# A change to a kernel

A Trainium2 kernel in raw Bass. Each change is traced through the code before it is run; then its result is given, and at the end why.

## The inputs

The reference program's inputs, by name, type and shape:

~~~text
L0_attn_hidden_states: float32 [2, 512, 512]
L0_attn_qkv_w: float32 [512, 1536]
L0_attn_qkv_b: float32 [1536]
L0_attn_out_w: float32 [512, 512]
L0_attn_out_b: float32 [512]
L0_ffn_W_gate: float32 [1376, 512]
L0_ffn_W_up: float32 [1376, 512]
L0_ffn_W_down: float32 [512, 1376]
L1_attn_Win: float32 [64, 512]
L1_attn_bin: float32 [64]
L1_attn_ln1_w: float32 [4, 64]
L1_attn_ln1_b: float32 [4, 64]
L1_attn_phz_re: float32 [4, 64]
L1_attn_phz_im: float32 [4, 64]
L1_attn_lc_re: float32 [4, 64]
L1_attn_lc_im: float32 [4, 64]
L1_attn_sc_lin: float32 [4, 64]
L1_attn_ln2_w: float32 [4, 64]
L1_attn_ln2_b: float32 [4, 64]
L1_attn_W1: float32 [4, 256, 64]
L1_attn_b1: float32 [4, 256]
L1_attn_W2: float32 [4, 64, 256]
L1_attn_b2: float32 [4, 64]
L1_attn_lnl_w: float32 [64]
L1_attn_lnl_b: float32 [64]
L1_attn_Wout: float32 [512, 64]
L1_attn_bout: float32 [512]
L1_ffn_w_gate: float32 [8, 170, 64]
L1_ffn_w_up: float32 [8, 170, 64]
L1_ffn_w_down: float32 [8, 64, 170]
~~~

## The kernel

This version passes the check below. Parts that the changes do not touch are left out, as marked.

~~~python
import numpy as np
import concourse.bass as bass
from concourse import mybir
f32 = mybir.dt.float32
f32r = mybir.dt.float32r
bf16 = mybir.dt.bfloat16
ALU = mybir.AluOpType
ACT = mybir.ActivationFunctionType
AX = mybir.AxisListType
P = 128
B, S, E, H = 2, 512, 512, 32
D = E // H
NT = S // P
KC = E // P
FC = 11
GROUPS = 8
ROWS = 48
HEAD_ROWS = ROWS + 2
PAIRS = 16
EPS = 1e-5
MASK_L, MASK_R = 652.0, -408.0
DEPTH, C1, F1 = 4, 64, 256
OCT, H8 = 8, 170
HID1 = OCT * H8
def oct_signs():
    s = np.zeros((8, 8, 8), np.float32)
    s[0, 0, 0] = 1.0
    for i in range(1, 8):
        s[0, i, i] = s[i, 0, i] = 1.0
        s[i, i, 0] = -1.0
    for a, b, c in [(1, 2, 3), (1, 4, 5), (1, 7, 6), (2, 4, 6), (2, 5, 7), (3, 4, 7), (3, 6, 5)]:
        for x, y, z in ((a, b, c), (b, c, a), (c, a, b)):
            s[x, y, z], s[y, x, z] = 1.0, -1.0
    return np.array([[s[i ^ k, i, k] for k in range(8)] for i in range(8)], np.float32)
A_TILES = [[(0, 3, 0)], [(0, 2, 0), (0, 0, 384)], [(0, 1, 0), (1, 1, 256)], [(1, 3, 0)], [(1, 2, 0), (1, 0, 384)]]
B_TILES = [[(0, 0, 0)], [(0, 1, 0), (0, 3, 384)], [(0, 2, 0), (1, 2, 256)], [(1, 0, 0)], [(1, 1, 0), (1, 3, 384)]]
PARTS = 5
TASKS = PARTS * GROUPS
LAG = 5
SCORE_SLOTS = TASKS + LAG
SLOTS = SCORE_SLOTS + FC + 1
U_DOWN, U_OUT = 34, 45
UNITS = U_OUT + KC
Q_UNIT, K_UNIT, V_UNIT = (0, 8, 12, 18), (1, 9, 13, 19), 2
FFN_UNIT = [6, 7, 10, 11, 14, 15, 16, 17] + list(range(20, 34))
IN_FRONT = 3 * KC
FILL = 6
TRIPLES = (U_DOWN - FILL) * KC
JOBS = U_DOWN - KC
QK_OF = {**{u: (0, c) for c, u in enumerate(Q_UNIT)}, **{u: (1, c) for c, u in enumerate(K_UNIT)}}
FFN_OF = {u: w for w, u in enumerate(FFN_UNIT)}
COPIED = [u for u in sorted(QK_OF) if u >= FILL]
def job(u):
    return u if u < V_UNIT else u - KC
LAST_DOWN = SCORE_SLOTS + FC
NORM_STATS, NORM_ROWS, NORM_TURN = SCORE_SLOTS + 3, SCORE_SLOTS + 5, SCORE_SLOTS + 7
def block_at(i, kt):
    return next((x, c) for x, blocks in enumerate(B_TILES) for i0, kt0, c in blocks if (i0, kt0) == (i, kt))
def triple_slot(k):
    return max(-1, (k - IN_FRONT) * SCORE_SLOTS // (TRIPLES - IN_FRONT))
def triples_in(s):
    return [k for k in range(TRIPLES) if triple_slot(k) == s]
def units_after(s):
    return [FILL + k // KC for k in triples_in(s - 1) if k % KC == KC - 1]
def unit_slot(u):
    return triple_slot(KC * (u - FILL) + KC - 1) if u >= FILL else -1
def raw_in_slot(s):
    return [u for u in range(RAW_HEAD, U_DOWN + RAW) if max(0, unit_slot(min(u - 9, U_DOWN - 1)) + 1) == s]
def split_in_slot(s):
    return [u for u in range(FILL, U_DOWN + SPLIT) if (unit_slot(u - SPLIT) + 1 + (u >= U_DOWN) if u - SPLIT >= FILL else 0) == s]
def rest_in_slot(s):
    return [u for u in sorted(QK_OF) if u >= FILL and unit_slot(u) + 4 == s]
def written_in(s):
    return [u for u in sorted(QK_OF) if u >= FILL and unit_slot(u) + 5 == s]
def read_in(s):
    return next((g for g in range(1, GROUPS) if (1 if g == 1 else max(PARTS * g - 5, unit_slot(K_UNIT[g // 2]) + 7)) == s), None)
def down_in(s):
    f = s - (SCORE_SLOTS + 1)
    return f if 0 <= f < FC else None
def parted_in(s):
    early = {SCORE_SLOTS - 5: 0, SCORE_SLOTS - 3: 1}
    f = down_in(s + 2)
    return early.get(s, f if f is not None and f >= 2 else None)
def context_in(s):
    return {LAST_DOWN - 1: (0, 1), LAST_DOWN: (2, 3)}.get(s, ())
def score_in(s):
    return divmod(s, PARTS) if s < TASKS else None
def prob_in(s):
    return divmod(s - LAG, PARTS) if 0 <= s - LAG < TASKS else None
def max_in(s):
    g, x = divmod(s, PARTS)
    j = {3: 2 * g, 0: 2 * g - 1}.get(x, -1)
    return j if 0 <= j < PAIRS else None
def pv_in(s):
    g, kt = divmod(s - 11, PARTS)
    return (g, kt) if s >= 11 and g < GROUPS and kt <= NT else None
def ctx_in(s):
    return (s - 16) // PARTS if s >= 16 and (s - 16) % PARTS == 0 and (s - 16) // PARTS < GROUPS else None
def turns_in(s):
    return {NORM_TURN: (0, 1), NORM_TURN + 1: (2, 3)}.get(s, ())
def turn_order():
    at = {}
    for s in range(SLOTS):
        if ctx_in(s) is not None:
            at["ctx", ctx_in(s)] = len(at)
        if max_in(s) is not None:
            at["max", max_in(s)] = len(at)
        for kc in turns_in(s):
            at["xn", kc] = len(at)
        for kc in context_in(s):
            at["ctxf", kc] = len(at)
    return at
TURN = turn_order()
TURNS = len(TURN)
def turn_banks():
    banks = list(range(KC))
    for b in range(B):
        banks += [x % 2 if kind in ("xn", "ctxf") else 0 for kind, x in TURN]
    banks += [2 * (kc % 2) for kc in range(KC)]
    return [(k, banks[:n].count(k)) for n, k in enumerate(banks)]
TURN_BANK = turn_banks()
HI_BY_ACT = FILL + 3
RAW_HEAD = 12
RAW, SPLIT = 4, 5
WARM = 10
COPIES = (50, 49)
def copies_in(b, s):
    at = [9 + 36 * n // COPIES[b] for n in range(COPIES[b])]
    return at.count(s)
X_OUT, X_BACK = (24, 25, 26, 27), (32, 33, 34, 35)
W_GATE, W_UP, W_DOWN = range(3)
FLAT = OCT * H8 * C1 // P
HCOLS = FC * P
SIGN = oct_signs()
PRE, ENTRY = 4, [("norm", 5), ("prep", 2), ("rows", 3), ("turn", 0, 1), ("turn", 1, 1), ("turn", 2, 1), ("turn", 3, 2), ("proj", 2)]
LAYER = [("var", 0, 3), ("spread", 0, 2), ("scan", 0, 4), ("unturn", 0, 3), ("conv", 0, 2),
         ("var", 1, 3), ("spread", 1, 1), ("mlp", 1, 0, 1), ("mlp", 1, 1, 1), ("mlpout", 1, 2)]
MORE = {("unturn", 2), ("unturn", 4), ("var", 5)}
LAST = [("var", 2 * DEPTH, 3), ("spread", 2 * DEPTH, 2), ("last", 0, 2), ("last", 1, 2), ("last", 2, 2), ("last", 3, 0)]
def items1():
    out = []
    for b in range(B):
        out += [("hid", b, f, m, half) for f in range(FC) for m in range(2) for half in range(2)]
        out += [("down", b, pr, f) for pr in range(2) for f in range(FC)]
    return out
def steps1():
    items = items1()
    seq, n = [], 0
    def take(k):
        nonlocal n
        for _ in range(k):
            if n < len(items):
                seq.append(("item", n, items[n]))
                n += 1
    take(PRE)
    for *step, k in ENTRY:
        seq.append(tuple(step))
        take(k)
    for l in range(DEPTH):
        for name, half, *rest in LAYER:
            seq.append((name, 2 * l + half, *rest[:-1]))
            take(rest[-1] + ((name, 2 * l + half) in MORE))
    for *step, k in LAST:
        seq.append(tuple(step))
        take(k)
    take(len(items))
    return seq
STEPS1 = steps1()
DOWN_HI = [unit_slot(U_DOWN - SPLIT + n) + 1 if n < SPLIT else min(SCORE_SLOTS - 3 + n, LAST_DOWN) for n in range(FC + KC)]
AHEAD, HS = 4, 4
TD_PART = 6
def down_number(b, pr, f):
    return FC * (2 * b + pr) + f
LAST_ROWS = down_number(B - 1, 1, FC - HS)
HALVES = (slice(0, E // 2), slice(E // 2, E))
def program(nc, A, out):
    at = [0]
    def sb(name, shape, dt, offset=None):
        size = int(np.prod(shape[1:])) * (2 if dt == bf16 else 4)
        if offset is None:
            offset = at[0]
            at[0] += (size + 31) // 32 * 32
        return nc.alloc_sbuf_tensor_at(name, shape, dt, offset=BASE + offset)
    BASE = (nc.sbuf_base + 31) // 32 * 32
# ... lines 185 to 187 left out
    seq_mean = sb("seq_mean", [P, B], f32)
    o_bias = at[0]
    rope_cos = sb("rope_cos", [P, S], f32)
    rope_sin = sb("rope_sin", [P, S], f32)
# ... lines 192 to 209 left out
    X = sb("X", [P, NT, E], f32)
# ... lines 211 to 227 left out
    V = sb("V", [P, NT, H * 32], f32)
# ... lines 229 to 233 left out
    probs_T = [[sb(f"probs_T{n}{x}", [P, 2, 512], f32, offset=o_pt0 + 4096 * x if n == 0 and x < 3 else o_pt + 4096 * (PARTS * n + x - 3))
                for x in range(PARTS)] for n in range(2)]
# ... lines 236 to 300 left out
    NORM = [(X, xn_first, XN1[0]), (x_next, xn_later[0], XN1[0]), (x_next, xn_later[1], XN1[0]), (X, xn_last, XN1[1])]
    def bank(name):
        return nc.alloc_psum_tensor(name, [P, 512], f32)[:, :]
    score_ps = nc.alloc_psum_tensor("score_ps", [P, 2, 512], f32)
    scoreT_ps = nc.alloc_psum_tensor("scoreT_ps", [P, 2, 512], f32)
    one_turn_ps = bank("one_turn_ps")
    ctx_ps = bank("ctx_ps")
# ... lines 308 to 311 left out
    V_BANKS = [scoreT_ps[:, 0, :], scoreT_ps[:, 1, :], ctx_ps, one_turn_ps]
    out_ps = [proj_ps[1], ctx_ps, proj_ps[0], one_turn_ps]
    OUT_TILES = (3, 0, 1, 2)
# ... lines 315 to 318 left out
    LAST_BANKS = [[entry_ps, spread_ps], [small_ps, chain_ps]]
    mlp_silu = [re_state, im_state, re_rows, im_rows]
    def sem(name):
        return nc.alloc_semaphore(name)
# ... lines 323 to 434 left out
    x2_d = nc.dram_tensor("x2_scratch", (B, NT, P, E), f32, kind="Internal").ap()
    tern_d = [nc.dram_tensor(f"tern{w}", (2, P * FLAT), f32, kind="Internal").ap() for w in range(3)]
    rows_d = [[nc.dram_tensor(f"rows{t}{b}", (KC, 8, HEAD_ROWS, S), f32, kind="Internal").ap() for t in range(2)] for b in range(B)]
    arr_d = [nc.dram_tensor(f"arranged{w}", shape, f32, kind="Internal").ap() for w, shape in
             enumerate(((E, HCOLS), (E, HCOLS), (HCOLS, E)))]
    def block_of(w, i, k, rows, width):
        return (0 if SIGN[i, k] > 0 else P * FLAT) + (i ^ k) * rows * width
# ... lines 442 to 458 left out
    ARRANGE = arrangement()
    def wide(ap, n):
        return ap.unsqueeze(1).broadcast_to([P, n, ap.shape[-1]])
    def F32(t):
        return t.bitcast(f32)
    def unit_free(n):
        b, u = divmod(n, UNITS)
        if V_UNIT <= u < FILL:
            return (v_used, (KC - 1) * b + u - V_UNIT + 1) if u < FILL - 1 else (v_done, NT * (b + 1))
        if u < U_DOWN:
            return proj_done, JOBS * b + job(u) + 1
        if u < U_OUT:
            return down_used, FC * b + u - U_DOWN + 1
        return out_used, KC * b + u - U_OUT + 1
    def rope_job(b, u):
        return 8 * b + 2 * QK_OF[u][1] + QK_OF[u][0]
    def written(b, t, c, x):
        return rows_d[b][t][c][:, 2 + D * x:2 + D * x + D, :].rearrange("h d s -> d h s")
    def hi_by_act(n):
        u = n % UNITS
        return u < HI_BY_ACT or u >= U_DOWN
    def copied(b, key):
        return turn_released(use(b, key))
    def turn_released(n):
        k, before = TURN_BANK[n]
        return turn_free[k], before + 1
    def turn_bank(n):
        return turn_ps[TURN_BANK[n][0]]
    def turn_done(n):
        return turn_free[TURN_BANK[n][0]]
    def job_bank(u):
        return first_ps[job(u)] if job(u) < 2 else proj_ps[job(u) % 2]
    def norm_use(k, kc):
        return kc if k == 0 else use(k - 1, ("xn", kc)) if k <= B else KC + TURNS * B + kc
    def use(b, key):
        return KC + TURNS * b + TURN[key]
    def released(b, u):
        return job_released(b, job(u))
    def job_released(b, n):
        copied_jobs = [job(u) for u in COPIED]
        if n in copied_jobs:
            return rope_copied, len(COPIED) * b + copied_jobs.index(n) + 1
        return proj_free, (JOBS - len(COPIED)) * b + sum(k not in copied_jobs for k in range(n + 1))
    with nc.Block() as block:
        @block.sync
        def _(sp):
# ... lines 505 to 509 left out
            def load(b, u):
                n = b * UNITS + u
                if n >= 2 * UNITS:
                    return
                if n >= RAW:
                    sp.wait_ge(unit_ready, n - RAW + 1)
                sp.dma_start(raw[n % RAW][:, :], w_dram[n % UNITS]).then_inc(raw_in[n % RAW], 16)
            def write_rows(b, u):
                t, c = QK_OF[u]
                r = rope_job(b, u)
                sp.wait_ge(rows_hi_ready, r + 1)
                for x in ((0, 2), (0, 1))[t]:
                    sp.dma_start(written(b, t, c, x), F32(rows_hi[t][:, :])).then_inc(rows_stored, 16)
                sp.wait_ge(rows_lo_ready, r + 1)
                sp.dma_start(written(b, t, c, (1, 2)[t]), F32(rows_lo[t][:, :])).then_inc(rows_stored, 16)
            def read_rows(b, g):
                n = GROUPS * b + g
                c, h = g // 2, 4 * (g % 2)
                sp.wait_ge(rows_stored, 96 * (KC * b + c + 1))
                if g == 0:
                    sp.wait_ge(edges_in, 32 * (b + 1))
                if n >= 3:
                    sp.wait_ge(scoreT_done, PARTS * (n - 2))
                for t, stack in enumerate((q_st, k_st)):
                    for hh in range(2):
                        sp.dma_start(F32(stack[n % 3][64 * hh:64 * hh + HEAD_ROWS, :, :]),
                                     rows_d[b][t][c][h + hh:h + 4:2].rearrange("p r s -> r p s")).then_inc(stack_in[n % 3], 16)
            def write_edges(b):
                for t in range(2):
                    sp.dma_start(rows_d[b][t][:, :, 0:2, :], A["edges"][t]).then_inc(edges_in, 16)
# ... lines 540 to 587 left out
            assert not copies
            sp.wait_ge(arranged, 16 * len(ARRANGE))
            sp.wait_ge(turned_ready, 8 * B)
            sp.wait_ge(pv_done, GROUPS * B)
            for dst, src in ((w1T[:, :, :], A["w1T"]), (w2T[:, :, :, :], A["w2T"]), (woT[:, :], A["woT"]), (bout[:, :], A["bout"].partition_broadcast(P))):
                sp.dma_start(dst, src).then_inc(small1_in, 16)
# ... lines 594 to 609 left out
        def _(pool):
            nc.gpsimd.memset(half[:, :], -0.5).then_inc(ones_set, 1)
            nc.gpsimd.memset(V[:, :, :], 1.0).then_inc(ones_set, 1)
            def split(n):
                if not hi_by_act(n):
                    pool.wait_ge(raw_in[n % RAW], 16 * (n // RAW + 1))
                    if n >= SPLIT:
                        pool.wait_ge(*unit_free(n - SPLIT))
                    nc.gpsimd.tensor_scalar(w_hi[n % SPLIT][:, :], raw[n % RAW][:, :], 1.0, 0.0, ALU.mult, ALU.add).then_inc(hi_done, 1)
                pool.wait_ge(hi_done, n + 1)
                nc.gpsimd.tensor_tensor(w_lo[n % SPLIT][:, :], raw[n % RAW][:, :], F32(w_hi[n % SPLIT][:, :]),
                                        ALU.subtract).then_inc(unit_ready, 1)
            def rope_lo(b, u):
                t, r = QK_OF[u][0], rope_job(b, u)
                pool.wait_ge(rows_hi_ready, r + 1)
                if r >= 2:
                    pool.wait_ge(rows_stored, 96 * (r // 2))
                nc.gpsimd.tensor_tensor(rows_lo[t][:, :], turned_rows[t][:, :], F32(rows_hi[t][:, :]), ALU.subtract).then_inc(rows_lo_ready, 1)
            def join_maxima(b, j):
                pool.wait_ge(part_ready, TASKS * b + PARTS * (j // 2) + (3, 5)[j % 2])
                if PAIRS * b + j == 0:
                    pool.wait_ge(cols_set, 1)
                if PAIRS * b + j >= 2:
                    b0, j0 = divmod(PAIRS * b + j - 2, PAIRS)
                    pool.wait_ge(turned, use(b0, ("max", j0)) + 1)
                maxima = row_max[:, j % 2, :].rearrange("p (t h) -> p t h", t=NT)
                hi, lo = (max_cols[:, j % 2, :, x:34:32] for x in range(2))
                nc.gpsimd.tensor_scalar(hi, maxima, 1.0, 0.0, ALU.mult, ALU.add).then_inc(max_hi, 1)
                pool.wait_ge(max_hi, PAIRS * b + j + 1)
                nc.gpsimd.tensor_tensor(lo, maxima, F32(hi), ALU.subtract).then_inc(max_ready, 1)
            def keep_causal(b, s):
                g, x = prob_in(s)
                pool.wait_ge(probs_ready, TASKS * b + s - LAG + 1)
                for _, _, c in B_TILES[x]:
                    block = probs_T[g % 2][x][:, :, c:c + P]
                    m = nc.gpsimd.affine_select(out=block, in_=block, pattern=[[0, 2], [1, P]], compare_op=ALU.is_ge, fill=0.0,
                                                base=0, channel_multiplier=-1)
                m.then_inc(probs_masked, 1)
# ... lines 648 to 652 left out
                def step(ins):
                    steps[0] += 1
                    ins.then_inc(ph_step, 1)
                    pool.wait_ge(ph_step, steps[0])
# ... lines 657 to 674 left out
            def norm_rstd(k):
                pool.wait_ge(mv_ready, NT * (k + 1))
                nc.gpsimd.tensor_scalar(var_eps0[:, :], mean_var[:, :, 1], EPS, 1.0, ALU.add, ALU.mult).then_inc(eps_added, 1)
                pool.wait_ge(eps_added, k + 2)
                nc.gpsimd.tensor_tensor(rstd[:, :], var_eps0[:, :], half[:, 0:NT], ALU.pow).then_inc(rstd_ready, 1)
# ... lines 680 to 715 left out
            def table_start(l):
                if l == 2:
                    pool.wait_ge(centred, 1)
                if l >= 3:
                    pool.wait_ge(conv_done, l - 2)
                nc.gpsimd.tensor_scalar(rotation[l % 3][:, :, 0], polar_v[:, 4:6, l], 1.0, 0.0, mult, add).then_inc(tab_step, 1)
            def table_double(l, e):
                m, T = 1 << e, rotation[l % 3]
                base = l * (1 + 4 * 9) + 1 + 4 * e
                pool.wait_ge(tab_step, base)
                nc.gpsimd.tensor_scalar(tab_a[:, :, 0:m], T[:, :, 0:m], T[:, 0, m - 1:m], 1.0, mult, mult).then_inc(tab_step, 1)
                nc.gpsimd.tensor_scalar(tab_b[:, :, 0:m], T[:, :, 0:m], T[:, 1, m - 1:m], 1.0, mult, mult).then_inc(tab_step, 1)
                pool.wait_ge(tab_step, base + 2)
                nc.gpsimd.tensor_tensor(T[:, 0, m:2 * m], tab_a[:, 0, 0:m], tab_b[:, 1, 0:m], sub).then_inc(tab_step, 1)
                nc.gpsimd.tensor_tensor(T[:, 1, m:2 * m], tab_b[:, 0, 0:m], tab_a[:, 1, 0:m], add).then_inc(tab_step, 1)
# ... lines 731 to 749 left out
            for step in STEPS1:
                if step[0] != "item":
                    chain = step[0]
                if step[0] == "item":
                    _, n, it = step
                    nxt = items1()[n + AHEAD] if n + AHEAD < len(items1()) else None
                    if nxt and nxt[0] == "down":
                        _, b, pr, f = nxt
                        d = down_number(b, pr, f)
                        pool.wait_ge(hs1_hi, d + 1)
                        nc.gpsimd.tensor_tensor(hsL[d % HS][:, :], hidden1_T[:, f, 256 * pr:256 * pr + 256], F32(hsH[d % HS][:, :]),
                                                sub).then_inc(hs1_ready, 1)
                    if todo and nxt and nxt[0] == "hid" and chain not in ("proj", "conv", "mlpout", "var"):
                        l, e = todo.pop(0)
                        table_start(l) if e < 0 else table_double(l, e)
# ... lines 765 to 768 left out
                elif step in (("spread", 0), ("conv", 2)):
                    l = 2 if step[0] == "spread" else 3
                    todo += [(l, -1)] + [(l, e) for e in range(9)]
        @block.tensor
        def _(pe):
            def turn(b, key, blocks):
                n = use(b, key)
                if TURN_BANK[n][1]:
                    pe.wait_ge(turn_done(n), TURN_BANK[n][1])
                for c, src in enumerate(blocks):
                    m = nc.tensor.transpose(turn_bank(n)[:, c * P:(c + 1) * P], src, ident[:, :])
                m.then_inc(turned, 1)
            def passes(acc, lh, ll, rh, rl, first, last):
                nc.tensor.matmul(acc, lh, rh, start=first, stop=False)
                nc.tensor.matmul(acc, ll, rh, start=False, stop=False)
                return nc.tensor.matmul(acc, lh, rl, start=False, stop=last)
            def unit(b, u):
                n = UNITS * b + u
                return w_hi[n % SPLIT], w_lo[n % SPLIT]
            def max_turn(b, j):
                pe.wait_ge(max_ready, PAIRS * b + j + 1)
                if PAIRS * b + j == 0:
                    pe.wait_ge(ident_rounded, 1)
                n = use(b, ("max", j))
                if TURN_BANK[n][1]:
                    pe.wait_ge(turn_done(n), TURN_BANK[n][1])
                for qt in range(NT):
                    m = nc.tensor.matmul(turn_bank(n)[0:34, qt * P:(qt + 1) * P], max_cols[:, j % 2, qt, :], ident_r[:, :], start=True, stop=True)
                m.then_inc(turned, 1)
            def stacks(b, j, hh):
                n = (GROUPS * b + j // 2) % 3
                rows = slice(64 * hh, 64 * hh + HEAD_ROWS)
                return q_st[n][rows, j % 2, :], k_st[n][rows, j % 2, :]
            def scores(b, g, x):
                for part, (i, qt, c) in enumerate(A_TILES[x]):
                    for hh in range(2):
                        q, k = stacks(b, 2 * g + i, hh)
                        m = nc.tensor.matmul(score_ps[:, hh, c:c + (qt + 1) * P], q[:, qt * P:(qt + 1) * P], k[:, 0:(qt + 1) * P],
                                             start=part == 0, stop=True, skip_group_check=part > 0)
                m.then_inc(score_done, 1)
            def scores_T(b, g, x):
                for part, (i, kt, c) in enumerate(B_TILES[x]):
                    for hh in range(2):
                        q, k = stacks(b, 2 * g + i, hh)
                        m = nc.tensor.matmul(scoreT_ps[:, hh, c:c + S - kt * P], k[:, kt * P:(kt + 1) * P], q[:, kt * P:],
                                             start=part == 0, stop=True, skip_group_check=part > 0)
                m.then_inc(scoreT_done, 1)
            def norm_turn(k, chunks=range(KC)):
                pe.wait_ge(xn_ready, NT * (k + 1))
                for kc in chunks:
                    n = norm_use(k, kc)
                    if TURN_BANK[n][1]:
                        pe.wait_ge(turn_done(n), TURN_BANK[n][1])
                    for t in range(NT):
                        m = nc.tensor.transpose(turn_bank(n)[:, t * P:(t + 1) * P], NORM[k][1][:, t, kc * P:(kc + 1) * P], ident[:, :])
                    m.then_inc(turned, 1)
            def job_part(b, u, kc):
                if kc == 0:
                    pe.wait_ge(unit_ready, UNITS * b + u + 1)
                    if job(u) >= 2:
                        pe.wait_ge(*job_released(b, job(u) - 2))
                    elif b:
                        pe.wait_ge(gate4_ready, NT * (b - 1) + job(u) + 1)
                wh, wl = unit(b, u)
                c = slice(kc * P, (kc + 1) * P)
                m = passes(job_bank(u), wh[:, c], wl[:, c], xn_hi[:, kc, :], xn_lo[:, kc, :], kc == 0, kc == KC - 1)
                if kc == KC - 1:
                    m.then_inc(proj_done, 1)
            def fill(b, s):
                for k in triples_in(s):
                    job_part(b, FILL + k // KC, k % KC)
            pe.wait_ge(ones_set, 2)
            for n in range(WARM):
                nc.tensor.matmul(proj_ps[1][:, 0:P], V[:, 0, 0:P], V[:, 0, 0:P], start=True, stop=True)
            pe.wait_ge(ident_in, 16)
            for t in range(NT):
                pe.wait_ge(xn_ready, t + 1)
                for kc in range(KC):
                    m = nc.tensor.transpose(turn_bank(norm_use(0, kc))[:, t * P:(t + 1) * P], xn_first[:, t, kc * P:(kc + 1) * P], ident[:, :])
                    if t == NT - 1:
                        m.then_inc(turned, 1)
            for b in range(B):
                for u in (Q_UNIT[0], K_UNIT[0]):
                    for kc in range(KC):
                        if u == 0:
                            n0 = norm_use(b, kc)
                            pe.wait_ge(*turn_released(n0))
# ... lines 856 to 858 left out
                for kc in range(KC):
                    if b == 0 and kc == 1:
                        pe.wait_ge(ones_set, 2)
                        pe.wait_ge(asum_ready, 3)
                        nc.tensor.matmul(proj_ps[1][:, 0:3], V[:, 0, 0:P], abs_sums[:, :], start=True, stop=True).then_inc(tot_ready, 1)
                    pe.wait_ge(unit_ready, UNITS * b + V_UNIT + kc + 1)
                    wh, wl = unit(b, V_UNIT + kc)
# ... lines 866 to 875 left out
                for s in range(SLOTS):
                    if score_in(s):
                        g, x = score_in(s)
                        if s == 0:
                            pe.wait_ge(v_written, NT * (b + 1))
                            pe.wait_ge(*job_released(b, 1))
                        if x == 0:
                            n = GROUPS * b + g
                            pe.wait_ge(stack_in[n % 3], 64 * (n // 3 + 1))
                        if s:
                            pe.wait_ge(part_ready, TASKS * b + s)
                        scores(b, g, x)
                    if prob_in(s):
                        g, x = prob_in(s)
                        if x in (0, 2):
                            pe.wait_ge(*copied(b, ("max", 2 * g + x // 2)))
                        if s > LAG:
                            pe.wait_ge(probs_ready, TASKS * b + s - LAG)
                        scores_T(b, g, x)
                    fill(b, s)
                    if max_in(s) is not None:
                        max_turn(b, max_in(s))
                    if context_in(s):
                        for kc in context_in(s):
                            turn(b, ("ctxf", kc), [ctx_rows[:, t, kc * P:(kc + 1) * P] for t in range(NT)])
                    if down_in(s) is not None:
                        f = down_in(s)
                        pe.wait_ge(hs_ready, FC * b + f + 1)
                        pe.wait_ge(unit_ready, UNITS * b + U_DOWN + f + 1)
                        if f == 0:
                            pe.wait_ge(probs_ready, TASKS * (b + 1))
                        wh, wl = unit(b, U_DOWN + f)
                        for t in range(NT):
                            c = slice(t * P, (t + 1) * P)
                            m = passes(down_ps[t], hsh[f % 2][:, c], hsl[f % 2][:, c], wh[:, :], wl[:, :], f == 0, f == FC - 1)
                        m.then_inc(down_used, 1)
                    if ctx_in(s) is not None:
                        g = ctx_in(s)
                        pe.wait_ge(ctx_copied, GROUPS * b + g + 1)
                        turn(b, ("ctx", g), [ctx_sums[:, t * P:(t + 1) * P] for t in range(NT)])
                    if pv_in(s) and pv_in(s)[1] < NT:
                        g, kt = pv_in(s)
                        if kt == 0:
                            pe.wait_ge(probs_masked, TASKS * b + PARTS * (g + 1))
                            pe.wait_ge(v_written, NT * (b + 1))
                            if GROUPS * b + g:
                                pe.wait_ge(ctx_copied, GROUPS * b + g)
                        for h in range(4):
                            x, c = block_at(h // 2, kt)
                            m = nc.tensor.matmul(ctx_ps[32 * h:32 * h + 32, kt * P:S], V[:, kt, (4 * g + h) * 32:(4 * g + h + 1) * 32],
                                                 probs_T[g % 2][x][:, h % 2, c:c + S - kt * P], start=kt == 0, stop=kt == NT - 1,
                                                 skip_group_check=True)
                        if kt == NT - 1:
                            m.then_inc(pv_done, 1)
                    if turns_in(s):
                        pe.wait_ge(*job_released(b, JOBS - 1))
                        norm_turn(b + 1, turns_in(s))
                for kc in range(KC):
                    pe.wait_ge(*copied(b, ("ctxf", kc)))
                    pe.wait_ge(unit_ready, UNITS * b + U_OUT + kc + 1)
                    wh, wl = unit(b, U_OUT + kc)
                    for x, i in enumerate(OUT_TILES):
                        if kc == 0 and x == 2:
                            pe.wait_ge(*copied(b, ("ctxf", KC - 2)))
                            pe.wait_ge(*copied(b, ("ctxf", KC - 1)))
                        c = slice(i * P, (i + 1) * P)
                        m = passes(out_ps[x], ctx_hi[:, kc, c], ctx_lo[:, kc, c], wh[:, :], wl[:, :], kc == 0, kc == KC - 1)
                        if x == NT - 1:
# ... lines 944 to 946 left out
            def hidden_item(n, b, f, mm, halfway):
# ... lines 948 to 966 left out
                for kc in range(2 * halfway, 2 * halfway + 2):
                    lhs = T[:, kc, f * P:(f + 1) * P]
                    nc.tensor.matmul(hid1_ps[u % 4], lhs, xh[:, kc, :], start=kc == 0, stop=False)
                    m = nc.tensor.matmul(hid1_ps[u % 4], lhs, xl[:, kc, :], start=False, stop=kc == KC - 1)
                if halfway:
                    m.then_inc(hid1_done, 1)
            def down_product(b, pr, f, t):
                d, c = down_number(b, pr, f), slice(t * P, (t + 1) * P)
                nc.tensor.matmul(down1_ps[(pr + b) % 2][t], hsH[d % HS][:, c], down_w1[:, f, :], start=f == 0, stop=False)
                return nc.tensor.matmul(down1_ps[(pr + b) % 2][t], hsL[d % HS][:, c], down_w1[:, f, :], start=False, stop=f == FC - 1)
            def down_item(b, pr, f):
                d = down_number(b, pr, f)
# ... lines 979 to 994 left out
            for step in STEPS1:
# ... lines 996 to 1007 left out
                elif kind == "prep":
                    pe.wait_ge(summed, DEPTH + 1)
                    m = nc.tensor.matmul(small_ps[:, 16:17 + DEPTH], centre_m[:, :], b2sum[:, :], start=True, stop=True)
                    m.then_inc(biases_done, 1)
                elif kind == "proj":
# ... lines 1013 to 1024 left out
                elif kind == "conv":
                    l = step[1] // 2
                    pe.wait_ge(conv_done, l + 1)
                    nc.tensor.matmul(chain_ps, centre_s[:, l, :], y_rows[:, :], start=False, stop=True, skip_group_check=True).then_inc(centred, 1)
                elif kind == "var":
                    q = step[1]
# ... lines 1031 to 1062 left out
                elif kind == "last":
# ... lines 1064 to 1067 left out
                    for b in range(B):
                        rows = slice(64 * b, 64 * b + 64)
                        nc.tensor.matmul(LAST_BANKS[i % 2][b], act_rows[rows, i * P:(i + 1) * P], woT[rows, :], start=True, stop=True)\
                            .then_inc(last_proj_done, 1)
        @block.scalar
        def _(act):
            def copy_out(n, dst):
                act.wait_ge(turned, n + 1)
                return nc.scalar.activation(dst, turn_bank(n)[:, :], ACT.Copy)
            def max_out(b, j):
                n, g = use(b, ("max", j)), GROUPS * b + j // 2
                act.wait_ge(turned, n + 1)
                for hh in range(2):
                    m = nc.scalar.activation(q_st[g % 3][64 * hh:64 * hh + 2, j % 2, :], turn_bank(n)[32 * hh:32 * hh + 2, :], ACT.Copy)
                m.then_inc(turn_done(n), 1)
            def rope_hi(b, u):
                t, r = QK_OF[u][0], rope_job(b, u)
                act.wait_ge(turned_ready, r + 1)
                if r >= 2:
                    act.wait_ge(rows_stored, 96 * (r // 2))
                nc.scalar.activation(rows_hi[t][:, :], turned_rows[t][:, :], ACT.Copy).then_inc(rows_hi_ready, 1)
            def rope_copy(b, u):
                (t, c), r = QK_OF[u], rope_job(b, u)
                ps, bias = job_bank(u), qk_bias[:, 4 * t + c:4 * t + c + 1]
                act.wait_ge(proj_done, JOBS * b + job(u) + 1)
                act.wait_ge(turned_ready, r - 1)
                nc.scalar.activation(by_cos[t][:, :], ps[:, :], ACT.Identity, bias=bias)
                nc.scalar.activation(by_sin[t][0:64, :], ps[64:128, :], ACT.Identity, bias=bias[64:128])
                nc.scalar.activation(by_sin[t][64:128, :], ps[0:64, :], ACT.Identity, bias=bias[0:64]).then_inc(rope_copied, 1)
            def load_rows(w, T, done, chunks):
                for kc in chunks:
                    act.dma_start(F32(T[:, kc, :]), arr_d[w][kc * P:(kc + 1) * P, :]).then_inc(done, 16)
            def magnitudes():
                act.wait_ge(wc_in, 48)
                for w in range(3):
                    nc.scalar.activation(tern_over[w][:, :], tern_w[w][:, :], ACT.Abs, accum_out=abs_sums[:, w:w + 1]).then_inc(asum_ready, 1)
            def norm_hi(k, chunks=range(KC)):
                for kc in chunks:
                    copy_out(norm_use(k, kc), NORM[k][2][0][:, kc, :]).then_inc(xh_ready, 1)
            def split_hi(n):
                act.wait_ge(raw_in[n % RAW], 16 * (n // RAW + 1))
                if n >= SPLIT:
                    act.wait_ge(*unit_free(n - SPLIT))
                act.wait_ge(hi_done, n)
                nc.scalar.activation(w_hi[n % SPLIT][:, :], raw[n % RAW][:, :], ACT.Copy).then_inc(hi_done, 1)
            def ffn_tanh(b, u):
                w = FFN_OF[u]
                if w % 2 == 0:
                    n = FC * b + w // 2
                    act.wait_ge(proj_done, JOBS * b + job(u) + 1)
                    if n:
                        act.wait_ge(*(released(b, FFN_UNIT[w - 2]) if w else released(b - 1, FFN_UNIT[-2])))
                    nc.scalar.activation(gate_tanh[:, :], proj_ps[job(u) % 2][:, :], ACT.Tanh, scale=0.5).then_inc(tanh_ready, 1)
# ... lines 1121 to 1126 left out
            for b in range(B):
# ... lines 1128 to 1130 left out
                split_hi(UNITS * b + FILL)
                rope_hi(b, K_UNIT[0])
                for u in range(FILL + 1, HI_BY_ACT):
                    split_hi(UNITS * b + u)
# ... lines 1135 to 1138 left out
                                         V_BANKS[i].rearrange("p (h d) -> p h d", d=D), ACT.Copy).then_inc(v_written, 1)
                if b == 0:
                    for w in range(3):
                        act.wait_ge(tern_ready, w + 1)
                        nc.scalar.activation(tern_pos[w][:, :], F32(tern_neg[w][:, :]), ACT.Copy, scale=-1.0).then_inc(wp_ready, 1)
                for s in range(SLOTS):
                    if prob_in(s):
                        g, x = prob_in(s)
                        n = GROUPS * b + g
                        if x == 0 and n >= 2:
                            act.wait_ge(pv_done, n - 1)
                        if x == 0 and g == 0:
                            act.wait_ge(*((combined, 2 * NT * b) if b else (tern_stored, 96)))
                        act.wait_ge(scoreT_done, TASKS * b + s - LAG + 1)
                        nc.scalar.activation(probs_T[g % 2][x][:, :, :], scoreT_ps[:, :, :], ACT.Exp, scale=0.25).then_inc(probs_ready, 1)
                    if pv_in(s) and pv_in(s)[1] == NT:
                        g = pv_in(s)[0]
                        act.wait_ge(pv_done, GROUPS * b + g + 1)
                        if g:
                            act.wait_ge(turned, use(b, ("ctx", g - 1)) + 1)
                        nc.scalar.activation(ctx_sums[:, :], ctx_ps[:, :], ACT.Copy).then_inc(ctx_copied, 1)
                    for u in units_after(s):
                        if u in FFN_OF:
                            ffn_tanh(b, u)
                        else:
                            rope_copy(b, u)
                    for u in units_after(s - 2):
                        if u in QK_OF:
                            rope_hi(b, u)
                    if max_in(s) is not None:
                        max_out(b, max_in(s))
                    if parted_in(s) is not None:
                        f = parted_in(s)
                        if f == 0:
# ... lines 1173 to 1185 left out
                    norm_hi(b + 1, turns_in(s))
                    if b == B - 1 and s == SCORE_SLOTS:
                        act.wait_ge(scoreT_done, TASKS * (b + 1))
                        act.wait_ge(arranged, 16 * len(ARRANGE))
                        load_rows(W_GATE, gate_w1, tg_in, range(KC))
                        load_rows(W_UP, up_w1, tu_in, range(2, KC))
# ... lines 1192 to 1209 left out
            for step in STEPS1:
                kind = step[0]
                if kind == "item":
                    _, n, it = step
                    if it[0] == "hid" and it[3] == 0 and it[4] == 1:
# ... lines 1215 to 1219 left out
                        nc.scalar.activation(t1[f % 2][:, :], hid1_ps[2 * n1 % 4], ACT.Silu, scale=scales[:, 0:1]).then_inc(silu1_made, 1)
                    nxt = items1()[n + AHEAD] if n + AHEAD < len(items1()) else None
                    if nxt and nxt[0] == "down":
                        _, b, pr, f = nxt
# ... lines 1224 to 1228 left out
                    if it[0] == "down" and it[3] == FC - 1:
                        _, b, pr, f = it
                        final = b == B - 1 and pr == 1
                        if not final:
                            act.wait_ge(down1_used, down_number(b, pr, f) + 1)
                        act.wait_ge(hid1_made, FC * (b + 1))
# ... lines 1235 to 1271 left out
        def _(dve):
            def minus_hi(n, dst, hi):
                nc.vector.tensor_tensor(dst, turn_bank(n)[:, :], F32(hi), ALU.subtract).then_inc(turn_done(n), 1)
# ... lines 1275 to 1287 left out
            def norm_stats(k):
                if k in (1, 2):
                    dve.wait_ge(xb_in, 16 * k)
                if k:
                    dve.wait_ge(xn_ready, NT * k)
                for t in range(NT):
                    nc.vector.bn_stats(stat[:, t, :], NORM[k][0][:, t, :]).then_inc(stats, 1)
                for t in range(NT):
                    dve.wait_ge(stats, NT * k + t + 1)
                    nc.vector.bn_aggr(mean_var[:, t, :], stat[:, t, :]).then_inc(mv_ready, 1)
            def first_stats(t):
                dve.wait_ge(x_in[t], 16)
                nc.vector.bn_stats(stat[:, t, :], X[:, t, :]).then_inc(stats, 1)
                dve.wait_ge(stats, t + 1)
                nc.vector.bn_aggr(mean_var[:, t, :], stat[:, t, :]).then_inc(mv_ready, 1)
            def first_rows(t):
                dve.wait_ge(mv_ready, t + 1)
                dve.wait_ge(rstd_ready, t // 2 + 1)
                nc.vector.tensor_scalar(xn_first[:, t, :], X[:, t, :], mean_var[:, t, 0:1], rstd[:, t:t + 1],
                                        ALU.subtract, ALU.mult).then_inc(xn_ready, 1)
            def norm_rows(k):
                dve.wait_ge(mv_ready, NT * (k + 1))
                dve.wait_ge(rstd_ready, k + 2)
                for t in range(NT):
                    nc.vector.tensor_scalar(NORM[k][1][:, t, :], NORM[k][0][:, t, :], mean_var[:, t, 0:1], rstd[:, t:t + 1],
                                            ALU.subtract, ALU.mult).then_inc(xn_ready, 1)
            def norm_lo(k, chunks=range(KC)):
                for kc in chunks:
                    dve.wait_ge(xh_ready, KC * k + kc + 1)
                    minus_hi(norm_use(k, kc), NORM[k][2][1][:, kc, :], NORM[k][2][0][:, kc, :])
# ... lines 1318 to 1331 left out
            def rope_first(b, u):
                (t, c), r = QK_OF[u], rope_job(b, u)
                ps, bias = job_bank(u), qk_bias[:, 4 * t + c:4 * t + c + 1]
                dve.wait_ge(proj_done, JOBS * b + job(u) + 1)
                if r >= 2:
                    dve.wait_ge(turned_ready, r - 1)
                nc.vector.scalar_tensor_tensor(out=by_cos[t][:, :], in0=ps[:, :], scalar=bias, in1=rope_cos[:, :],
                                               op0=ALU.add, op1=ALU.mult).then_inc(cos_ready, 1)
                nc.vector.scalar_tensor_tensor(out=by_sin[t][0:64, :], in0=ps[64:128, :], scalar=bias[64:128], in1=rope_sin[64:128, :],
                                               op0=ALU.add, op1=ALU.mult).then_inc(sin_half, 1)
                nc.vector.scalar_tensor_tensor(out=by_sin[t][64:128, :], in0=ps[0:64, :], scalar=bias[0:64], in1=rope_sin[0:64, :],
                                               op0=ALU.add, op1=ALU.mult).then_inc(proj_free, 1)
            def rope_times(b, u):
                (t, c), r = QK_OF[u], rope_job(b, u)
                dve.wait_ge(*released(b, u))
                nc.vector.tensor_tensor(by_cos[t][:, :], by_cos[t][:, :], rope_cos[:, :], ALU.mult).then_inc(cos_ready, 1)
                nc.vector.tensor_tensor(by_sin[t][:, :], by_sin[t][:, :], rope_sin[:, :], ALU.mult).then_inc(sin_half, 1)
            def rope_second(b, u):
                (t, c), r = QK_OF[u], rope_job(b, u)
                dve.wait_ge(cos_ready, r + 1)
                dve.wait_ge(sin_half, r + 1)
                dve.wait_ge(*released(b, u))
                if r >= 2:
                    dve.wait_ge(rows_lo_ready, r - 1)
                nc.vector.tensor_tensor(turned_rows[t][:, :], by_cos[t][:, :], by_sin[t][:, :], ALU.subtract if u in COPIED else ALU.add)\
                    .then_inc(turned_ready, 1)
            def first_ropes(b):
                for u in (Q_UNIT[0], K_UNIT[0]):
                    rope_first(b, u)
                    rope_second(b, u)
            def bias_sums(b):
                for x, i in enumerate(OUT_TILES):
                    dve.wait_ge(bias_step, 2 * NT * b + x + 1)
                    nc.vector.scalar_tensor_tensor(out=X[:, i, :], in0=down_tanh[i][:, :], scalar=0.25, in1=X[:, i, :],
                                                   op0=ALU.mult, op1=ALU.add).then_inc(bias_step, 1)
# ... lines 1367 to 1373 left out
            for b in range(B):
# ... lines 1375 to 1393 left out
                for s in range(SLOTS):
                    if score_in(s):
                        row_maxima(b, s)
                    if ctx_in(s) is not None:
# ... lines 1398 to 1405 left out
                        nc.vector.reciprocal(rinv[:, :], c3[:, :, D]).then_inc(rinv_ready, 1)
                        dve.wait_ge(rinv_ready, GROUPS * b + g + 1)
                        nc.vector.tensor_tensor(ctx_rows[:, :, g * 64:(g + 1) * 64].rearrange("p t (h d) -> p t h d", d=D),
                                                c3[:, :, 0:D].rearrange("p (t h) d -> p t h d", t=NT),
# ... lines 1410 to 1460 left out
            def step_done(ins):
                steps[0] += 1
                ins.then_inc(conv_step, 1)
                dve.wait_ge(conv_step, steps[0])
# ... lines 1465 to 1485 left out
            def chain_biases():
                dve.wait_ge(biases_done, 1)
                nc.vector.tensor_copy(b2c[:, :], small_ps[:, 16:17 + DEPTH]).then_inc(biases_made, 1)
            def centre_input():
                w = winR[:, :, 64:128]
                dve.wait_ge(win_in, 16)
                nc.vector.tensor_reduce(win_mean[:, :], w, AX.X, ALU.add).then_inc(win_step, 1)
                dve.wait_ge(win_step, 1)
                nc.vector.tensor_scalar(win_mean[:, :], win_mean[:, :], 1.0 / C1, None, ALU.mult).then_inc(win_step, 1)
                dve.wait_ge(win_step, 2)
                nc.vector.tensor_tensor(w, w, win_mean[:, :].unsqueeze(2).broadcast_to([P, KC, C1]), ALU.subtract).then_inc(win_step, 1)
            def normed(q):
                dve.wait_ge(spread_done, q + 1)
                dve.wait_ge(c_ready, q + 1)
                nc.vector.tensor_tensor(unit_rows[:, :], c_rows[:, :], spread_ps[:, :], ALU.mult).then_inc(unit_made, 1)
            def finish(t):
                b, i = divmod(t, NT)
                if t == 0:
                    dve.wait_ge(xb_in, 32)
                dve.wait_ge(gate1_ready, t + 1)
                dve.wait_ge(last_kept, 2 * i + b + 1)
                nc.vector.tensor_tensor(last_rows[b][:, i, :], last_rows[b][:, i, :], gate1[b][:, i, :], ALU.mult).then_inc(last_gated, 1)
                dve.wait_ge(last_gated, t + 1)
                nc.vector.tensor_tensor(X2[b][:, i, :], X2[b][:, i, :], last_rows[b][:, i, :], ALU.add).then_inc(fin, 1)
            def finish_halves():
                b, i, t = B - 1, NT - 1, B * NT - 1
                dve.wait_ge(last_kept, B * NT)
                for x, half in enumerate(HALVES):
                    dve.wait_ge(gate1_ready, t + x + 1)
                    nc.vector.tensor_tensor(last_rows[b][:, i, half], last_rows[b][:, i, half], gate1[b][:, i, half], ALU.mult).then_inc(last_gated, 1)
                    dve.wait_ge(last_gated, t + x + 1)
                    nc.vector.tensor_tensor(X2[b][:, i, half], X2[b][:, i, half], last_rows[b][:, i, half], ALU.add).then_inc(fin, 1)
# ... lines 1518 to 1654 left out
def kernel(**inputs):
    import concourse.bacc as bacc
    from concourse.bass_utils import run_bass_kernel_spmd
    nc = bacc.Bacc("TRN2", target_bir_lowering=False, num_devices=1)
    arrays = {name: np.ascontiguousarray(a) for name, a in {**layout(inputs), **constants()}.items()}
    A = {name: nc.dram_tensor(name, a.shape, mybir.dt.from_np(a.dtype), kind="ExternalInput").ap() for name, a in arrays.items()}
    out = nc.dram_tensor("out", (B, NT, P, E), f32, kind="ExternalOutput").ap()
    program(nc, A, out)
    r = run_bass_kernel_spmd(nc, [arrays], core_ids=[0])
    return r.results[0]["out"].reshape(B, S, E)
~~~

## The check

Each version is built for the chip and then run in the instruction-level simulator with its race detector on. The run must end, and the outputs must be finite and agree with the reference within bounds. A version can fail by a data race, a semaphore race, a deadlock, NaN or inf, wrong values, a read of memory that it has not written, or a refusal by the build. The simulator fills memory that was never written with NaN and refuses most reads of bytes that still belong to an earlier tile.

## Change 1, to the kernel above

~~~diff
--- before.py
+++ after.py
@@ -36,7 +36,7 @@
 B_TILES = [[(0, 0, 0)], [(0, 1, 0), (0, 3, 384)], [(0, 2, 0), (1, 2, 256)], [(1, 0, 0)], [(1, 1, 0), (1, 3, 384)]]
 PARTS = 5
 TASKS = PARTS * GROUPS
-LAG = 5
+LAG = 4
 SCORE_SLOTS = TASKS + LAG
 SLOTS = SCORE_SLOTS + FC + 1
 U_DOWN, U_OUT = 34, 45
@@ -57,7 +57,7 @@
 def block_at(i, kt):
     return next((x, c) for x, blocks in enumerate(B_TILES) for i0, kt0, c in blocks if (i0, kt0) == (i, kt))
 def triple_slot(k):
-    return max(-1, (k - IN_FRONT) * SCORE_SLOTS // (TRIPLES - IN_FRONT))
+    return DEAL[k]
 def triples_in(s):
     return [k for k in range(TRIPLES) if triple_slot(k) == s]
 def units_after(s):
@@ -73,7 +73,7 @@
 def written_in(s):
     return [u for u in sorted(QK_OF) if u >= FILL and unit_slot(u) + 5 == s]
 def read_in(s):
-    return next((g for g in range(1, GROUPS) if (1 if g == 1 else max(PARTS * g - 5, unit_slot(K_UNIT[g // 2]) + 7)) == s), None)
+    return next((g for g in range(1, GROUPS) if (1 if g == 1 else max(PARTS * g - 10 + LAG, unit_slot(K_UNIT[g // 2]) + 7)) == s), None)
 def down_in(s):
     f = s - (SCORE_SLOTS + 1)
     return f if 0 <= f < FC else None
@@ -91,20 +91,42 @@
     g, x = divmod(s, PARTS)
     j = {3: 2 * g, 0: 2 * g - 1}.get(x, -1)
     return j if 0 <= j < PAIRS else None
+PV_VISITS = ((0,), (1, 2, 3))
+PV_FIRST = LAG + 6
 def pv_in(s):
-    g, kt = divmod(s - 11, PARTS)
-    return (g, kt) if s >= 11 and g < GROUPS and kt <= NT else None
+    g, x = divmod(s - PV_FIRST, PARTS)
+    return (g, PV_VISITS[x]) if 0 <= g < GROUPS and x < len(PV_VISITS) else None
+def pv_copied_in(s):
+    g, x = divmod(s - PV_FIRST, PARTS)
+    return g if 0 <= g < GROUPS and x == len(PV_VISITS) else None
 def ctx_in(s):
-    return (s - 16) // PARTS if s >= 16 and (s - 16) % PARTS == 0 and (s - 16) // PARTS < GROUPS else None
+    g, x = divmod(s - PV_FIRST, PARTS)
+    return g if 0 <= g < GROUPS and x == 3 else None
+def deal():
+    held = [43 * (score_in(s) is not None) + 33 * (prob_in(s) is not None) + 22 * (max_in(s) is not None) + 53 * (ctx_in(s) is not None)
+            + (sum((14, 86, 64, 43, 22)[kt + 1] for kt in (-1, *pv_in(s)[1])) if pv_in(s) else 0) for s in range(SCORE_SLOTS)]
+    triple = 70
+    length = (triple * (TRIPLES - IN_FRONT) + sum(held)) / SCORE_SLOTS
+    at, room = [-1] * IN_FRONT, 0
+    for s in range(SCORE_SLOTS):
+        room += length - held[s]
+        while len(at) < TRIPLES and room >= triple / 2 and at.count(s) < 3:
+            k = len(at)
+            if k % KC == 0 and at[k - KC - 1] >= max(s - 1, 0):
+                break
+            at.append(s)
+            room -= triple
+    return at + [SCORE_SLOTS - 1] * (TRIPLES - len(at))
 def turns_in(s):
     return {NORM_TURN: (0, 1), NORM_TURN + 1: (2, 3)}.get(s, ())
+DEAL = deal()
 def turn_order():
     at = {}
     for s in range(SLOTS):
+        if max_in(s) is not None:
+            at["max", max_in(s)] = len(at)
         if ctx_in(s) is not None:
             at["ctx", ctx_in(s)] = len(at)
-        if max_in(s) is not None:
-            at["max", max_in(s)] = len(at)
         for kc in turns_in(s):
             at["xn", kc] = len(at)
         for kc in context_in(s):
@@ -835,8 +857,13 @@
                 if kc == KC - 1:
                     m.then_inc(proj_done, 1)
             def fill(b, s):
-                for k in triples_in(s):
+                triples = triples_in(s)
+                for n, k in enumerate(triples):
+                    if n == len(triples) - 1 and max_in(s) is not None:
+                        max_turn(b, max_in(s))
                     job_part(b, FILL + k // KC, k % KC)
+                if not triples and max_in(s) is not None:
+                    max_turn(b, max_in(s))
             pe.wait_ge(ones_set, 2)
             for n in range(WARM):
                 nc.tensor.matmul(proj_ps[1][:, 0:P], V[:, 0, 0:P], V[:, 0, 0:P], start=True, stop=True)
@@ -893,8 +920,6 @@
                             pe.wait_ge(probs_ready, TASKS * b + s - LAG)
                         scores_T(b, g, x)
                     fill(b, s)
-                    if max_in(s) is not None:
-                        max_turn(b, max_in(s))
                     if context_in(s):
                         for kc in context_in(s):
                             turn(b, ("ctxf", kc), [ctx_rows[:, t, kc * P:(kc + 1) * P] for t in range(NT)])
@@ -913,19 +938,20 @@
                         g = ctx_in(s)
                         pe.wait_ge(ctx_copied, GROUPS * b + g + 1)
                         turn(b, ("ctx", g), [ctx_sums[:, t * P:(t + 1) * P] for t in range(NT)])
-                    if pv_in(s) and pv_in(s)[1] < NT:
-                        g, kt = pv_in(s)
-                        if kt == 0:
+                    if pv_in(s):
+                        g, tiles = pv_in(s)
+                        if 0 in tiles:
                             pe.wait_ge(probs_masked, TASKS * b + PARTS * (g + 1))
                             pe.wait_ge(v_written, NT * (b + 1))
                             if GROUPS * b + g:
                                 pe.wait_ge(ctx_copied, GROUPS * b + g)
-                        for h in range(4):
-                            x, c = block_at(h // 2, kt)
-                            m = nc.tensor.matmul(ctx_ps[32 * h:32 * h + 32, kt * P:S], V[:, kt, (4 * g + h) * 32:(4 * g + h + 1) * 32],
-                                                 probs_T[g % 2][x][:, h % 2, c:c + S - kt * P], start=kt == 0, stop=kt == NT - 1,
-                                                 skip_group_check=True)
-                        if kt == NT - 1:
+                        for kt in tiles:
+                            for h in range(4):
+                                x, c = block_at(h // 2, kt)
+                                m = nc.tensor.matmul(ctx_ps[32 * h:32 * h + 32, kt * P:S], V[:, kt, (4 * g + h) * 32:(4 * g + h + 1) * 32],
+                                                     probs_T[g % 2][x][:, h % 2, c:c + S - kt * P], start=kt == 0, stop=kt == NT - 1,
+                                                     skip_group_check=True)
+                        if NT - 1 in tiles:
                             m.then_inc(pv_done, 1)
                     if turns_in(s):
                         pe.wait_ge(*job_released(b, JOBS - 1))
@@ -1151,8 +1177,8 @@
                             act.wait_ge(*((combined, 2 * NT * b) if b else (tern_stored, 96)))
                         act.wait_ge(scoreT_done, TASKS * b + s - LAG + 1)
                         nc.scalar.activation(probs_T[g % 2][x][:, :, :], scoreT_ps[:, :, :], ACT.Exp, scale=0.25).then_inc(probs_ready, 1)
-                    if pv_in(s) and pv_in(s)[1] == NT:
-                        g = pv_in(s)[0]
+                    if pv_copied_in(s) is not None:
+                        g = pv_copied_in(s)
                         act.wait_ge(pv_done, GROUPS * b + g + 1)
                         if g:
                             act.wait_ge(turned, use(b, ("ctx", g - 1)) + 1)
~~~

### Trace

1. Hunks in order.
- `LAG` 5→4: SCORE_SLOTS 45→44, SLOTS 57→56. The scoreT_ps, probs_T, down, parted and norm slots shift.
- `triple_slot` becomes a lookup in `DEAL`. unit_slot, split, raw and rope slots follow it.
- `read_in`: the bound is now `PARTS * g - 10 + LAG`.
- pv: visits `(0,)` and `(1,2,3)`, then the copy, then ctx. `deal()` is new, and turn order puts max before ctx (turn bank 0, `turned`, turn_free).
- PE `fill`: max_turn moves in front of the slot's last triple, and the old call is removed.
- PE pv loop runs over `tiles` (ctx_ps, pv_done). ACT copy uses `pv_copied_in` (ctx_sums, ctx_copied).

2. Names at import. `deal()` calls score_in, prob_in, max_in, ctx_in and pv_in, all defined before `DEAL = deal()`. DOWN_HI, which calls unit_slot, comes later. The weight tuple is indexed kt+1 = 0..4. No name is missing.

3. Does DEAL stay in order and legal? Held sum: 43·40 + 33·40 + 22·16 + 53·7 + 100·7 + 143·7 = 5464. Length = (7000+5464)/44 = 283.3.
- s=0: room 240, k 12,13,14.
- s=1: k 15,16,17, so unit 9 ends at 1.
- s=2: k 18,19; k=20 breaks because at[15]=1.
- Onward: unit 12 ends at 5, 13 at 7, 16 at 11, 17 at 13, 18 at 14, 19 at 17, 22 at 22, 24 at 27, 27 at 33, 28 at 34, 29 at 37, 30 at 39, 31 at 40, 32 at 42.
- s=43: k 109,110,111, leaving room 1.

All 112 are placed, so the fallback `[SCORE_SLOTS - 1] * 0` adds none. Unit 33 ends at 43 = SCORE_SLOTS-1, as 44 did with 45.

4. Can a job wait on a bank freed too late? `pe.wait_ge(*job_released(b, job(u) - 2))` at kc 0. From slot 1 on, the break demands that unit u-2 ended before slot s-1, so `units_after` serves it in slot s-1 or earlier. Example: k=20 in slot 3 needs unit 9, ended at 1, copied by ACT in slot 2. Closed.

5. Scores against maxima with the shorter lag. scores_T(g,0) is in slot 5g+4 and waits for max 2g, turned in slot 5g+3. scores_T(g,2) is in slot 5g+6 and waits for max 2g+1, turned in 5g+5. For g=7: slot 39 against 38, and 41 against 40. ACT runs max_out in those slots. Its exp of the same slot waits only for scores_T, which PE issues before fill. max_turn(2g) needs `part_ready` 5g+3, from slot 5g+2. max_out writes q_st rows of i=0, while scores x=3,4 read only i=1. Ordered with one slot to spare.

6. Read slots: g=1..7 give 1, 8, 9, 14, 19, 24, 29, all distinct, so `next` drops none. g=2 needs units 8 and 9 written, at slots 4 and 6. g=4 needs units 12 and 13, at 10 and 12. g=6 needs units 18 and 19, at 19 and 22. Reuse: g=3 waits `scoreT_done` 5, reached in PE slot 8; g=7 waits 25, reached in slot 28. All precede score slots 5g. `rows_stored` and `stack_in` keep the DMA order by full counts, which is what the Trainium skill's DMA page asks for.

7. pv for g: slots 5g+10, 5g+11, copy 5g+12, ctx 5g+13. The last is 45, 46, 47, 48, under SLOTS=56; ctxf is at 54 and 55. Masking: `probs_masked` 5(g+1) needs the exp of slot 5g+8. The next pv waits `ctx_copied`, whose copy is in slot 5g+12, ahead of 5g+15. Exp of group g+2 in slot 5g+14 waits for `pv_done`, last incremented at 5g+11. If tiles 1,2,3 run together, does `m` still name the last matmul? Yes: kt=3, h=3. Start stays on kt=0 only, with each head in its own quadrant, so no head clears another's written bits.

8. ctx and max now meet in slots 13, 18, ..., 38. PE order is max inside fill, then ctx; turn_order lists max first, so indices agree. Both use bank 0. PE ctx waits `turn_done` from ACT max_out, and DVE ctx waits for `turned`. Increments of turn_free[0] from ACT and DVE are serialised because PE waits for each before the next use. No semaphore ambiguity.

9. Could that meeting form a cycle? ACT before max_out in the same slot runs rope_hi for `units_after(s - 2)`, waiting for DVE `turned_ready`; DVE could stand at ctx. rope_hi falls at unit end + 3: 2, 4, 8, 10, 17, 20. None equals 13, 18 or 23. rope_copy of unit 19 is in slot 18 and waits `turned_ready` 6, i.e. unit 13, long done. ffn_tanh of unit 22 (slot 23) waits for unit 20, ended at 19; that of unit 24 (slot 28) waits for unit 22, ended at 22. No ring closes through the printed waits; the DVE slot lines for ropes and FFN are left out.

10. max_turn ahead of the last triple: with no triples in a slot (31, 36) the trailing branch calls it. Slot 31 has no maximum, and 36 has none. With one triple (28) it runs before it. Slot 40, the last maximum (j=15), has two triples. Each j is called once. Pool splits in a slot wait only for units ended earlier (`unit_slot(u - SPLIT) + 1`), so join_maxima is not held by the later triple.

11. Weights: Pool split(34) is at slot 37+2=39, with its hi at ACT slot 38. ACT hi of unit 39 is at slot 46 and waits for `down_used` 1, PE slot 45. `raw` load 38 is in slot 38 and waits for unit_ready 35, from Pool slot 39, which needs only ACT 38 and earlier raw. No ring.

12. Tail: parted f=0 is at slot 39 and f=1 at 41, f=2 at 45, down f=0 at 45. Slot 39 now also holds the last score task, where the old slot 40 did not. Its waits (`if f == 0:`) are left out, as is the address of hsh, so this overlap cannot be settled. Down waits `probs_ready` for all tasks, and PE passed max 15, hence `part_ready` 40, before it. Norm rows at 49 and turns at 51 follow pv 46 and ctx 48, with more room than before.

13. Weighing. No certain fault was found. The riskiest new access is the ctx turn sharing bank 0 with a max turn of the same slot; it is closed by `pe.wait_ge(turn_done(n), TURN_BANK[n][1])` with max first in TURN. The residue is the unprinted waits around parted f=0 and the DVE slot order. A pass is forecast.

Verdict before the run: it passes the check (chance of passing: 82 in 100).

### Result

The version passed the check.

## Why change 1 passed

A near version deadlocked:

~~~text
DeadlockException: Deadlock detected!
simulate(): machine quiescent with 21 timeline(s) still parked — deadlock:
  Core 0: PE waits for ACT, ACT waits for PE.
  Core 0: PE is stuck at I-2361 (Matmult, kernel.py:818): turn_free0 (Sem127) is 5 and must be >= 6. ACT I-5770 (Activation, kernel.py:1107) would add 1, but comes 1 instruction after I-5769, where ACT is stuck; 53 more instructions would add to it.
  Core 0: 
~~~

From that version to this one:

~~~diff
--- before.py
+++ after.py
@@ -111,5 +111,5 @@
     for s in range(SCORE_SLOTS):
         room += length - held[s]
-        while len(at) < TRIPLES and room >= triple / 2:
+        while len(at) < TRIPLES and room >= triple / 2 and at.count(s) < 3:
             k = len(at)
             if k % KC == 0 and at[k - KC - 1] >= max(s - 1, 0):
@@ -124,8 +124,8 @@
     at = {}
     for s in range(SLOTS):
+        if max_in(s) is not None:
+            at["max", max_in(s)] = len(at)
         if ctx_in(s) is not None:
             at["ctx", ctx_in(s)] = len(at)
-        if max_in(s) is not None:
-            at["max", max_in(s)] = len(at)
         for kc in turns_in(s):
             at["xn", kc] = len(at)
~~~

The place most easily broken is bank 0 of the turn banks. `ctx_in` now gives slots 13, 18, ..., 38, which are also maximum slots. PE calls `max_turn` inside `fill`, ahead of the ctx turn of the same slot. Each turn's wait value comes from its place in `TURN`, so that list must follow PE's program order. Moving the `max` test above the `ctx` test in `turn_order` does this.

The near version listed ctx first. Before slot 13, bank 0 has one input turn and maxima 0 to 3, which make 5 releases. Listing ctx 0 next gave maximum 4 a wait of 6. PE would then wait in `max_turn` for the release of a ctx turn that it issues only later. That matches "is 5 and must be >= 6" at a `Matmult`. ACT is likely parked on `turned`, before the `max_out` copies.

In the earlier passing kernel ctx fell in slots 16, 21, ..., 51 and maxima in slots with remainder 3 or 0 modulo 5. They never met, so the old list order was harmless. The rule comes from the code: a precomputed use number must match issue order. The message confirms it.

On a chip. No chip run of this version is shown, and a pass in the simulator leaves that open.

The trace in hindsight. The forecast was right, and step 8 decided it: max first in PE and in `TURN`, with both turns on bank 0.

Three details are false. Step 11, "`raw` load 38 is in slot 38": `raw_in_slot` ranges over `range(RAW_HEAD, U_DOWN + RAW)`, which ends at unit 37 (slot 35), and the lines that issue load 38 are left out. Step 10, "With one triple (28)": recounting `deal()` gives slot 28 two triples, k 77 and 78; slots 18 and 23 are the maximum slots with one. Step 3, "leaving room 1": the room ends at 0 apart from rounding, since 44 lengths equal 5464 + 7000. None of them changes the finding.

Step 9 left the DVE order of ropes and FFN open, and step 12 left the waits and the `hsh` address open. Both rested on left-out lines; the pass settles them for the simulator only.

To carry over. When a change moves two users of one bank into the same slot and their semaphore counts come from a precomputed list, compare the list's order within that slot with the order in which the engine's program issues them.
